# A change to a kernel

A Trainium2 kernel in raw Bass. Each change is traced through the code before it is run; then its result is given, and at the end why.

## The inputs

From the reference program:

~~~python
kernel_name = 'mk_flamingo_gated_d2_seqx_r4_cf8d42'
~~~

The reference program's inputs, by name, type and shape:

~~~text
x: float32 [16, 112, 256]
ctx_1024: float32 [16, 375, 256]
mask_BxS2_bk0: bool [16, 375]
g_xattn: float32 [2]
g_ffn: float32 [2]
L0_xattn_kv_gate: float32 []
L0_xattn_gamma_media: float32 [256]
L0_xattn_beta_media: float32 [256]
L0_xattn_gamma_lat: float32 [256]
L0_xattn_beta_lat: float32 [256]
L0_xattn_Wq: float32 [256, 512]
L0_xattn_Wk: float32 [256, 512]
L0_xattn_Wv: float32 [256, 512]
L0_xattn_Wout: float32 [512, 256]
L0_ffn_gate_w: float32 [8, 256]
L0_ffn_w1: float32 [8, 512, 256]
L0_ffn_w2: float32 [8, 256, 512]
L0_ffn_w3: float32 [8, 512, 256]
L1_xattn_g1: float32 [256]
L1_xattn_b1: float32 [256]
L1_xattn_g2: float32 [256]
L1_xattn_b2: float32 [256]
L1_xattn_Wq: float32 [256, 1024]
L1_xattn_Wkv: float32 [256, 2048]
L1_xattn_Wout: float32 [1024, 256]
L1_ffn_w1: float32 [1024, 256]
L1_ffn_conv_w: float32 [1024, 1, 3]
L1_ffn_conv_b: float32 [1024]
L1_ffn_w2: float32 [256, 1024]
~~~

## The kernel

This version passes the check below. Parts that the changes do not touch are left out, as marked.

~~~python
from contextlib import ExitStack
import concourse.bass as bass
from concourse import mybir
F32 = mybir.dt.float32
F16 = mybir.dt.float16
BF16 = mybir.dt.bfloat16
U8 = mybir.dt.uint8
I32 = mybir.dt.int32
ALU = mybir.AluOpType
ACT = mybir.ActivationFunctionType
AX = mybir.AxisListType
NSEQ, TOK, DIM = 16, 112, 256
CTX = 375
CT, CP = 3, 125
KEYS = TOK + CTX
KW = 488
KB = 2
HD = 64
EXPERTS, EB = 8, 4
FB = 8
CHUNK = 512
WSCALE = 64.0
LN_EPS = 1e-5
MASKED = 1e30
ROUND = 12582912.0
QMAX = 127.0
QMIN_SCALE = 1e-5
JITTER = 0.02
PASSES = ((0, 0), (0, 1), (1, 0))
# ... lines 30 to 32 left out
RES_CHUNKS = L0_CHUNKS + L1_CHUNKS
L1_AT = L0_CHUNKS + EXPERTS * MOE_CHUNKS
UP_WORDS, DOWN_WORDS = 4 * 2 * CHUNK, 2 * 2 * CHUNK
V_GAMMA, V_BETA, V_GLAT, V_BLAT = 0, 2, 4, 6
V_CONVW, V_CONVB = 16, 16 + 3 * FB
NVEC = V_CONVB + FB
V_GATED = NVEC
A_STEPS = 4 * NSEQ
PAIRS = A_STEPS + 8 * NSEQ
FIRST_STEP, LAST_STEP = -9, PAIRS + 21
PT_BUFS = 5
BATCHES = ((0, 6), (6, 16))
TILES = tuple((2 * TOK * (b - a) + EXPERTS * 127) // 128 for a, b in BATCHES)
SCATTERS = (3, 4)
XR_SLOTS = 10
ZERO_TILES, ZERO_FROM = (2, 3), (1, 57)
ZERO_PIECES = [[(t, min(ZERO_TILES[b], TILES[b] - t)) for t in range(0, TILES[b], ZERO_TILES[b])] for b in range(2)]
def is_pair(j):
    return 0 <= j < PAIRS
def layer_of(j):
    return 0 if j < A_STEPS else 1
def seq_of(j):
    return j // 4 if j < A_STEPS else (j - A_STEPS) // 8
def seq_of_group(g):
    return g if g < NSEQ else (g - NSEQ) // 2
def start_b(n):
    return A_STEPS + 8 * n
def batch_of(n):
    return 0 if n < BATCHES[0][1] else 1
def routed(b):
    return 4 * (BATCHES[b][1] - 1) + 10
def scatters(b):
    n0, n1 = BATCHES[b]
    return [(n, k) for n in range(n0, n1) for k in range(2)]
def first_tile_step(b):
    return routed(b) + 4 + -(-len(scatters(b)) // SCATTERS[b])
def tile(b, i):
    return i + (TILES[0] if b else 0)
def micro(j):
    found = [None, None, None]
    for b in range(2):
        i = j - first_tile_step(b)
        if 0 <= i < TILES[b]:
            found[0], found[2] = ("up", b, i, 0), ("up", b, i, 1)
        if 0 <= i - 1 < TILES[b]:
            found[1] = ("down", b, i - 1)
    return found
def slack(g):
    return 0 if g in (BATCHES[0][1] - 1, BATCHES[1][1] - 1) else 1
def combine_step(n):
    return start_b(n) - (6 if n in (BATCHES[0][0], BATCHES[1][0]) else 7)
F_STEPS = {"stats": 13, "rstd": 14, "rows": 15, "round": 16, "turn": 16, "up0": 17, "up1": 18, "sides0": 19,
           "sides1": 20, "tanh0": 19, "tanh1": 20, "act0": 20, "act1": 21, "max0": 20, "max1": 21, "rate": 22,
           "scale0": 23, "scale1": 24, "down": 26, "store": 27}
F_MIDDLE = {"stats": 13, "rstd": 14, "rows": 14, "round": 14, "turn": 15, "up0": 16, "up1": 17, "sides0": 18,
            "sides1": 19, "tanh0": 18, "tanh1": 19, "act0": 19, "act1": 20, "max0": 19, "max1": 20, "rate": 21,
            "scale0": 22, "scale1": 23, "down": 23, "store": 25}
F_QUICK = {"stats": 13, "rstd": 13, "rows": 13, "round": 13, "turn": 13, "up0": 14, "up1": 14, "sides0": 15,
           "sides1": 15, "tanh0": 15, "tanh1": 16, "act0": 16, "act1": 16, "max0": 16, "max1": 17, "rate": 17,
           "scale0": 18, "scale1": 18, "down": 20, "store": 21}
EARLY_UP, EARLY_MAX, EARLY_RATE, LATE_DOWN = ((NSEQ - 2, 0),), ((NSEQ - 2, 1),), (NSEQ - 3,), (NSEQ - 3,)
def on_vector(n, half):
    return n >= NSEQ - 2 and half == 1
def f_step(n, name):
    return start_b(n) + (F_QUICK if n >= NSEQ - 2 else F_MIDDLE if n == NSEQ - 3 else F_STEPS)[name]
def p_step(n, first, at):
    return max(4 * n + at, first)
def early(j):
    tasks = []
    for n in range(NSEQ):
        if not slack(n) and j == 4 * n + 10:
            tasks.append(("m_gate", n))
        if j == 4 * n + 9 + slack(n):
# ... lines 106 to 111 left out
    for n in range(NSEQ):
        if n not in LATE_DOWN and j == f_step(n, "down"):
            tasks.append(("f_down", n))
        for i in range(2):
# ... lines 116 to 121 left out
    for b in range(2):
        if j == routed(b) + 2:
            tasks.append(("route", b))
    for i in range(2):
# ... lines 126 to 128 left out
def late(j):
    tasks = []
    for n in range(NSEQ):
# ... lines 132 to 143 left out
        for i in range(2):
            if (n, i) not in EARLY_UP and j == f_step(n, f"up{i}"):
                tasks.append(("f_up", n, i))
        for i in range(2):
            if (n, i) not in EARLY_MAX and j == f_step(n, f"max{i}"):
                tasks.append(("f_max", n, i))
        if n in LATE_DOWN and j == f_step(n, "down"):
            tasks.append(("f_down", n))
        if n not in EARLY_RATE and j == f_step(n, "rate"):
            tasks.append(("f_rate", n))
    return tasks
EXPERT_STEP = 1
FFN_LOAD, FFN_SUM_STEP, WSUM_STEP, FFN_STEP = (52, 62), (56, 67), (59, 69), (60, 74)
L1_STEP, L1_SLOTS = 49, (4, 6, 7)
L1_ORDER = (0, 2, 4, 6, 8, 10, 1, 3, 5, 7, 9, 11, 12, 13, 14, 15)
def expert_chunks(j):
    i = j - EXPERT_STEP
    return range(3 * i // 2, 3 * (i + 1) // 2) if 0 <= 3 * i // 2 < EXPERTS * MOE_CHUNKS else range(0)
def l1_slot(c):
    return L1_SLOTS[c % len(L1_SLOTS)]
def l1_chunk(j):
    return range(j - L1_STEP, j - L1_STEP + 1) if 0 <= j - L1_STEP < L1_CHUNKS else range(0)
X0_TASKS = ("m_gate", "route", "wsum")
def ordinals():
    x0, x1 = [], []
    for j in range(FIRST_STEP, LAST_STEP + 1):
        if is_pair(j + 2):
            x0.append(("q", j + 2))
        for t in early(j):
            (x0 if t[0] in X0_TASKS else x1).append(t)
        found = micro(j)
        x0 += [m[:3] for m in found[:2] if m and m[0] == "down"]
        for t in late(j):
            (x0 if t[0] in X0_TASKS else x1).append(t)
    return {t: i + 1 for i, t in enumerate(x0)}, {t: i + 1 for i, t in enumerate(x1)}
X0_AT, X1_AT = ordinals()
def halves_in_step(j):
    return is_pair(j)
RING = 3
def ring_uses():
    uses = []
    for j in range(FIRST_STEP, LAST_STEP + 1):
        m = micro(j)
        if is_pair(j + 2):
            uses.append(("k", j + 2))
        if m[0]:
            uses.append(m[0])
        if is_pair(j):
            uses.append(("v", j))
        if m[2]:
            uses.append(m[2])
    return uses
RING_USES = ring_uses()
RING_AT = {use: i for i, use in enumerate(RING_USES)}
def build(nc, x_in, ctx_in, mask_in, weights_in, ffn_in, vectors_in, router_in, gates_in, out):
    with ExitStack() as stack:
        def sb(name, shape, dt=F32):
            return stack.enter_context(nc.sbuf_tensor(name, shape, dt))
        def ps(name):
            return stack.enter_context(nc.psum_tensor(name, [128, 512], F32))
        def sem(name):
            return stack.enter_context(nc.semaphore(name))
        def dram(name, shape, dt):
            return nc.dram_tensor(name, shape, dt, kind="Internal").ap()
# ... lines 208 to 212 left out
        W = sb("weights", [128, RES_CHUNKS * 2 * CHUNK], F16)
# ... lines 214 to 226 left out
        before = sb("earlier_token", [128, 128], F16)
# ... lines 228 to 240 left out
        X = sb("x", [TOK, NSEQ, DIM])
# ... lines 242 to 246 left out
        S = sb("scores", [TOK, 4, KEYS + 1])
        PR = sb("probs", [TOK, 4, 2, 512], F16)
        PT = [sb(f"probs_turned_{i}", [128, 8 * TOK + 16], F16) for i in range(PT_BUFS)]
        mask = sb("mask", [TOK, 2, KEYS + 1], BF16)
        mask8 = sb("mask_bytes", [TOK, CTX], U8)
        rmin = sb("score_min", [TOK, 4])
# ... lines 253 to 274 left out
        LG = sb("router_logits", [TOK, NSEQ, EXPERTS])
        R = sb("route_weights", [TOK, 2, NSEQ])
# ... lines 277 to 320 left out
        row_zeroed = sem("row_zeroed")
        stats_ready = {s: sem(f"stats_ready_{s}") for s in "PBMF"}
        rstd_ready = {s: sem(f"rstd_ready_{s}") for s in "PBMF"}
        ctx_normed, lat_normed = sem("ctx_normed"), sem("lat_normed")
        ctx_hi = {0: sem("ctx_hi_A"), 1: sem("ctx_hi_B")}
        ctx_lo = {0: sem("ctx_lo_A"), 1: sem("ctx_lo_B")}
        lat_hi = {0: sem("lat_hi_A"), 1: sem("lat_hi_B")}
        kv_ready = {0: sem("kv_ready_A"), 1: sem("kv_ready_B")}
        spilled = [sem("spilled_0"), sem("spilled_1")]
        kvb_loaded = [sem("kvb_loaded_0"), sem("kvb_loaded_1")]
        b_normed = sem("b_normed")
        q_hi = sem("q_hi")
        k_ready, k_hi, k_split = sem("k_ready"), sem("k_hi"), sem("k_split")
        v_ready, v_hi, v_split = sem("v_ready"), sem("v_hi"), sem("v_split")
        scores_ready, scores_masked = sem("scores_ready"), sem("scores_masked")
        probs_ready, probs_split = sem("probs_ready"), sem("probs_split")
        turned = [sem(f"probs_turned_{i}") for i in range(PT_BUFS)]
        values_summed, out_normed, o_hi = sem("values_summed"), sem("out_normed"), sem("o_hi")
        x0_filled, x0_drained = sem("x0_filled"), sem("x0_drained")
        x1_filled, x1_drained = sem("x1_filled"), sem("x1_drained")
        m_normed, row_hi, row_ready = sem("m_normed"), sem("row_hi"), sem("row_ready")
        chosen, route_shifted, route_exp, slots_ready = (
            sem("chosen"), sem("route_shifted"), sem("route_exp"), sem("slots_ready"))
        scattered = [sem("scattered_0"), sem("scattered_1")]
        up_loaded = [sem("up_loaded_0"), sem("up_loaded_1")]
        down_loaded = [sem("down_loaded_0"), sem("down_loaded_1")]
        xt_loaded = [sem("xt_loaded_0"), sem("xt_loaded_1")]
        up_ready, tanh_ready, gated, act_split = (
            sem("up_ready"), sem("tanh_ready"), sem("gated"), sem("act_split"))
        y_stored = [sem("y_stored_0"), sem("y_stored_1")]
        gathered, combined = sem("gathered"), sem("combined")
# ... lines 352 to 357 left out
        def w(chunk, part, col, n):
            at = (2 * chunk + part) * CHUNK + col
            return W[:, at:at + n]
        def expert_half(c, part):
            e, i = c // MOE_CHUNKS, c % MOE_CHUNKS
            if i < 4:
                return eup[:, e % 2, (2 * i + part) * CHUNK:(2 * i + part + 1) * CHUNK]
            return edown[:, e % 2, (2 * i - 8 + part) * CHUNK:(2 * i - 7 + part) * CHUNK]
        def expert_raw(c):
            e, i = c // MOE_CHUNKS, c % MOE_CHUNKS
            return raw[:, e % 2, i * CHUNK:(i + 1) * CHUNK]
        def raw4(i):
            return raw[:, (i // 4) % 2, (i % 4) * CHUNK:(i % 4 + 1) * CHUNK]
        def bank(*use):
            return bR[RING_AT[use] % RING]
        def layer_chunks(j):
            if j < A_STEPS:
                return L0_Q, L0_K, L0_V, 1
            half = (j - A_STEPS) // 4 % 2
            return L1_Q + half, L1_K + half, L1_V + half, 2
        def out_chunk(g):
            return L0_O if g < NSEQ else L1_O + 2 * ((g - NSEQ) % 2)
        def latent_vec(c, kb):
            return vec[:, c + kb:c + kb + 1], vec[:, c + KB + kb:c + KB + kb + 1]
        def turns_done(u):
            return 16 * (u // PT_BUFS + 1)
        block = stack.enter_context(nc.Block())
        STEPS = range(FIRST_STEP, LAST_STEP + 8)
        @block.sync
        def _(sp):
# ... lines 388 to 396 left out
            def zero_rows(b, t, n):
                rows = xs[b].rearrange("(p t) c -> p t c", p=128)
                zeros = xr[:, XR_SLOTS // 2:XR_SLOTS // 2 + n]
                if b:
                    sp.wait_ge(row_zeroed, 1)
                    zeros = zero_row.rearrange("p (o c) -> p o c", o=1).to_broadcast([128, n, 2 * DIM])
                sp.dma_start(rows[:, t:t + n], zeros).then_inc(rows_zeroed[b], 16)
            def load_mask(layer, n):
                sp.wait_ge(kv_ready[layer if n else 0], n if n or not layer else NSEQ)
                sp.dma_start(mask8[:], mask_in[n].to_broadcast([TOK, CTX])).then_inc(mask_loaded, 16)
            def load_rows(b, i):
                t = tile(b, i)
                if i == 0:
                    sp.wait_ge(scattered[b], 16 * len(scatters(b)))
                if t >= 2:
                    sp.wait_ge(up_ready, 2 * (t - 2) + 2)
                sp.dma_start_transpose(xT[:, t % 2], xs[b][128 * i:128 * i + 128, :])\
                    .then_inc(xt_loaded[t % 2], 16)
# ... lines 415 to 423 left out
                        sp.wait_ge(up_ready, 2 * (t - 2) + 2)
                    sp.dma_start(eup[:, t % 2], up_dram[e]).then_inc(up_loaded[t % 2], 16)
                else:
                    if t >= 2:
                        sp.wait_ge(x0_filled, X0_AT[("down",) + ((b, i - 2) if i >= 2 else (0, TILES[0] - 2 + i))])
                    sp.dma_start(edown[:, t % 2], down_dram[e]).then_inc(down_loaded[t % 2], 16)
            def store_result(b, i):
                t = tile(b, i)
                sp.wait_ge(x0_drained, X0_AT[("down", b, i)])
                sp.dma_start(ys[b][128 * i:128 * i + 128, :], yo[:, t % 2]).then_inc(y_stored[t % 2], 16)
            def turn_probs(u):
                if u >= PT_BUFS:
                    sp.wait_ge(values_summed, u - PT_BUFS + 1)
                else:
                    sp.wait_ge(zeros_set, 1)
                sp.wait_ge(probs_split, u + 1)
                sp.dma_start_transpose(PT[u % PT_BUFS][:, 0:8 * TOK].rearrange("p (j q) -> p j q", j=8),
                                       PR[:, u % 4].rearrange("p a c -> p (a c)"))\
                    .then_inc(turned[u % PT_BUFS], 16)
            for j in STEPS:
                if j == -2:
                    sp.dma_start(X[:, 6:NSEQ], x_in[6:NSEQ].rearrange("n t d -> t n d")).then_inc(x_loaded[3], 16)
                for b in range(2):
                    k, rest = divmod(j - ZERO_FROM[b], 2 - b)
                    if rest == 0 and 0 <= k < len(ZERO_PIECES[b]):
                        zero_rows(b, *ZERO_PIECES[b][k])
                if (j - 3) % 4 == 0 and 0 < (j + 5) // 4 < NSEQ:
                    load_mask(0, (j + 5) // 4)
                for n in range(NSEQ):
                    if j == start_b(n) - 6:
                        load_mask(1, n)
                for b in range(2):
                    i = j - first_tile_step(b)
                    if i == -2:
                        load_expert(b, 0, 0)
# ... lines 459 to 466 left out
                for n in range(NSEQ):
                    if j == f_step(n, "store"):
                        sp.wait_ge(out_ready, n + 1)
                        sp.dma_start(out[n], X[:, n]).then_inc(stored, 16)
                if is_pair(j):
                    for u in (2 * j, 2 * j + 1):
                        turn_probs(u)
                for b in range(2):
                    i = j - first_tile_step(b)
                    if 0 <= i - 1 < TILES[b]:
                        store_result(b, i - 1)
            sp.wait_ge(stored, 16 * NSEQ)
        @block.gpsimd
        def _(pool):
# ... lines 481 to 508 left out
            def after(instruction):
                own[0] += 1
                instruction.then_inc(pool_own, 1)
                pool.wait_ge(pool_own, own[0])
            def rstd(stage, n, cols):
                m, r = mv[stage], rs[stage]
                pool.wait_ge(stats_ready[stage], n + 1)
                after(pool.tensor_tensor(r[:, 0:cols], m[:, 0:cols, 1], growth[:, 0:cols], ALU.mult))
                after(pool.tensor_tensor(r[:, 0:cols], r[:, 0:cols], bias[:, 0:cols], ALU.add))
                pool.tensor_tensor(r[:, 0:cols], r[:, 0:cols], minus_half[:, 0:cols], ALU.pow)\
                    .then_inc(rstd_ready[stage], 1)
            def split_context(n, kb, layer):
                pool.wait_ge(x1_drained, X1_AT[("p_turn", n, kb)])
                if n == 0 and kb == 0:
                    pool.wait_ge(vectors_loaded, 48)
                c = 8 * layer + kb
                after(pool.tensor_scalar(aff[:, 0:CTX], rawT[:, kb], vec[:, c + V_GAMMA:c + V_GAMMA + 1],
                                         vec[:, c + V_BETA:c + V_BETA + 1], ALU.mult, ALU.add))
                pool.wait_ge(ctx_hi[layer], 2 * n + kb + 1)
                pool.tensor_tensor(kv[layer][:, n % 2, kb, 1, TOK:KEYS], aff[:, 0:CTX],
                                   kv[layer][:, n % 2, kb, 0, TOK:KEYS], ALU.subtract)\
                    .then_inc(ctx_lo[layer], 1)
                pool.wait_ge(ctx_lo[layer], 2 * n + kb + 1)
            def split_latents(layer, n):
# ... lines 533 to 546 left out
                for i, (lo, hi, _) in enumerate(places):
                    last = pool.tensor_tensor(lo, affl[:, i], hi, ALU.subtract)
                after(last)
                a, b = (MASKED, 0.0) if layer == 0 else (-MASKED, MASKED)
                if n >= 2 or layer:
                    used = 2 * (4 * (n - 2) + 4) if layer == 0 else 2 * max(A_STEPS, start_b(n - 1))
                    if layer and n < 2:
                        used = 2 * (A_STEPS - 4 * (1 - n))
                    pool.wait_ge(scores_masked, used)
                pool.wait_ge(mask_loaded, 16 * (layer * NSEQ + n + 1))
                pool.tensor_scalar(mask[:, n % 2, TOK:KEYS], mask8[:], a, b, ALU.mult, ALU.add)\
                    .then_inc(kv_ready[layer], 1)
            def split_row(n):
                pool.wait_ge(row_hi, n + 1)
                slot = n % XR_SLOTS
                pool.tensor_tensor(xr[0:TOK, slot, DIM:2 * DIM], xnm[:], xr[0:TOK, slot, 0:DIM],
                                   ALU.subtract).then_inc(row_ready, 1)
            def split_probs(u):
                pool.wait_ge(probs_ready, u + 1)
                pool.tensor_tensor(PR[:, u % 4, 1, 0:KEYS], S[:, u % 4, 0:KEYS],
                                   PR[:, u % 4, 0, 0:KEYS], ALU.subtract).then_inc(probs_split, 1)
            def split_hidden(b, i, half):
                t = tile(b, i)
                h = 2 * t + half
                f = act[:, h % 2].rearrange("p (m t) -> p m t", m=2)
                if t >= 2:
                    pool.wait_ge(x0_filled, X0_AT[("down",) + ((b, i - 2) if i >= 2 else (0, TILES[0] - 2 + i))])
                pool.wait_ge(gated, h + 1)
                after(pool.tensor_copy(aT[:, t % 2, 0, 2 * half:2 * half + 2], f))
                pool.tensor_tensor(aT[:, t % 2, 1, 2 * half:2 * half + 2], f,
                                   aT[:, t % 2, 0, 2 * half:2 * half + 2], ALU.subtract).then_inc(act_split, 1)
            def scatter(b, n, k):
                if (n, k) == scatters(b)[0]:
                    pool.wait_ge(slots_ready, b + 1)
                    pool.wait_ge(rows_zeroed[b], 16 * len(ZERO_PIECES[b]))
                pool.wait_ge(row_ready, n + 1)
                pool.indirect_dma_start(
                    xs[b], bass.IndirectOffsetOnAxis(ap=idx[:, k, n:n + 1], axis=0),
                    xr[0:TOK, n % XR_SLOTS], None).then_inc(scattered[b], 16)
# ... lines 586 to 612 left out
            def f_scale(n, j):
                h = hacts[n % 2][:, 4 * j:4 * j + 4, :]
                pool.wait_ge(x1_drained, X1_AT[("f_rate", n)])
                after(pool.tensor_tensor(h, h, rate2.rearrange("p (o t) -> p o t", o=1).to_broadcast([128, 4, TOK]),
                                         ALU.mult))
                after(pool.tensor_scalar(h, h, ROUND, None, ALU.add))
            def f_round(n):
                if n:
                    pool.wait_ge(x1_filled, X1_AT[("f_down", n - 1)])
                m = slice(0, FB // 2 if on_vector(n, 1) else FB)
                pool.tensor_scalar(q2T[:, m], hacts[n % 2][:, m], ROUND, None, ALU.subtract).then_inc(q2_ready, 1)
            pool.wait_ge(zeros_set, 1)
            for j in STEPS:
# ... lines 626 to 655 left out
                        split_latents(1, t[1])
                for n in range(NSEQ):
                    for i in range(2):
                        if not on_vector(n, i) and j == f_step(n, f"sides{i}"):
                            conv_sides(n, i)
                    for i in range(2):
                        if not on_vector(n, i) and j == f_step(n, f"scale{i}"):
                            f_scale(n, i)
                            if i == 1 or on_vector(n, 1):
                                f_round(n)
                if is_pair(j):
                    split_probs(2 * j)
                m = micro(j)[0]
                if m:
                    split_hidden(m[1], m[2], m[3])
                if is_pair(j):
                    split_probs(2 * j + 1)
                for b in range(2):
                    first = SCATTERS[b] * (j - routed(b) - 3)
                    for n, k in scatters(b)[max(first, 0):max(first + SCATTERS[b], 0)]:
                        scatter(b, n, k)
                for n in range(NSEQ):
                    if j == combine_step(n) - (1 if n in (BATCHES[0][0], BATCHES[1][0]) else 2):
                        gather(n)
        @block.scalar
        def _(act_e):
            def load_raw(r, at, n, src, col):
                act_e.dma_start(raw[:, at, 0:n * CHUNK], src[:, col * CHUNK:(col + n) * CHUNK])\
                    .then_inc(raw_loaded[at], 16)
            act_e.wait_ge(ctx_loaded[0], 16)
            load_raw(0, 0, 4, weights_in, 0)
# ... lines 687 to 689 left out
            def load_context(n):
                if n >= 2:
                    act_e.wait_ge(x1_filled, X1_AT[("p_turn", n - 2, 1)])
                act_e.dma_start(ctxb[0:CP, n % 2], ctx_in[n].rearrange("(t p) d -> p t d", p=CP))\
                    .then_inc(ctx_loaded[n % 2], 16)
            def spill_context(n):
                act_e.wait_ge(ctx_lo[1], 2 * n + 2)
                act_e.dma_start(kv_dram[n], kv[1][:, n % 2, :, :, TOK:KEYS]).then_inc(spilled[n % 2], 16)
            def reload_context(n):
                if n < 2:
                    act_e.wait_ge(spilled[n % 2], 16 * (NSEQ // 2))
                else:
                    act_e.wait_ge(v_ready, start_b(n - 1))
                act_e.dma_start(kv[1][:, n % 2, :, :, TOK:KEYS], kv_dram[n]).then_inc(kvb_loaded[n % 2], 16)
            def load_weights(j):
                if j == -3:
# ... lines 706 to 732 left out
            def round_chunk(c):
                if c % 4 == 0:
                    act_e.wait_ge(raw_loaded[c // 4], 16)
                act_e.activation(w(c, 0, 0, CHUNK), raw4(c), ACT.Copy, scale=WSCALE).then_inc(l0_hi, 1)
            def round_expert(c):
                e = c // MOE_CHUNKS
                if c % MOE_CHUNKS == 0:
                    act_e.wait_ge(raw_loaded[e % 2], 16 * (1 + e // 2 + 1))
                    if e >= 2:
                        act_e.wait_ge(ex_stored[e % 2], 32 * (e // 2))
                act_e.activation(expert_half(c, 0), expert_raw(c), ACT.Copy, scale=WSCALE).then_inc(ex_hi, 1)
            def round_l1_chunk(c):
                act_e.wait_ge(l1_loaded[c % len(L1_SLOTS)], 16 * (c // len(L1_SLOTS) + 1))
                act_e.activation(w(L0_CHUNKS + L1_ORDER[c], 0, 0, CHUNK), raw4(l1_slot(c)), ACT.Copy, scale=WSCALE).then_inc(l1_hi, 1)
            def exp(u):
                g = u // 8
                act_e.wait_ge(scores_masked, u + 1)
                if u % 8 == 0 and g >= 2:
                    act_e.wait_ge(out_normed, g - 1)
                act_e.activation(S[:, u % 4, 0:KEYS], S[:, u % 4, 0:KEYS], ACT.Exp,
                                 bias=rmin[:, u % 4:u % 4 + 1], scale=-1.0,
                                 accum_out=rsum[:, g % 2, u % 8:u % 8 + 1])
            def round_probs(u):
                if u >= 4:
                    act_e.wait_ge(turned[(u - 4) % PT_BUFS], turns_done(u - 4))
                act_e.activation(PR[:, u % 4, 0, 0:KEYS], S[:, u % 4, 0:KEYS], ACT.Copy).then_inc(probs_ready, 1)
            def round_q(j):
                act_e.wait_ge(x0_filled, X0_AT[("q", j)])
                if j >= 2:
                    act_e.wait_ge(scores_ready, 2 * (j - 1))
                act_e.activation(qT[:, j % 2, 0, :], bX0[:, 0:TOK], ACT.Copy, scale=-0.125 / WSCALE)\
                    .then_inc(q_hi, 1)
            def round_k(j):
                act_e.wait_ge(k_ready, j + 1)
                if j >= 2:
                    act_e.wait_ge(scores_ready, 2 * (j - 1))
                act_e.activation(kT[:, j % 2, 0, :], bank("k", j)[:, 0:KW], ACT.Copy, scale=1 / WSCALE)\
                    .then_inc(k_hi, 1)
            def round_v(j):
                act_e.wait_ge(v_ready, j + 1)
                if j >= 2:
                    act_e.wait_ge(values_summed, 2 * (j - 1))
                act_e.activation(vN[:, j % 2, 0], bank("v", j)[:].rearrange("p (t d) -> p t d", t=4), ACT.Copy,
                                 scale=1 / WSCALE).then_inc(v_hi, 1)
            def round_hidden(b, i, half):
                h = 2 * tile(b, i) + half
                act_e.wait_ge(up_ready, h + 1)
                if h >= 2:
                    act_e.wait_ge(act_split, h - 1)
                act_e.activation(act[:, h % 2], bank("up", b, i, half)[:, 0:256], ACT.Tanh, scale=0.5 / WSCALE)\
                    .then_inc(tanh_ready, 1)
            def copy_result(b, i):
                t = tile(b, i)
                act_e.wait_ge(x0_filled, X0_AT[("down", b, i)])
                if t >= 2:
                    act_e.wait_ge(y_stored[t % 2], 16 * (t // 2))
                act_e.activation(yo[:, t % 2], bX0[:, 0:DIM], ACT.Copy).then_inc(x0_drained, 1)
            def part(task):
                name, n = task[0], task[1]
                if name == "p_turn":
                    kb = task[2]
                    act_e.wait_ge(x1_drained, X1_AT[task])
                    if n >= 2:
                        act_e.wait_ge(spilled[n % 2], 16 * (n // 2))
                    act_e.activation(kv[1][:, n % 2, kb, 0, TOK:KEYS], rawT[:, kb], ACT.Identity,
                                     scale=vec[:, 8 + kb + V_GAMMA:9 + kb + V_GAMMA],
                                     bias=vec[:, 8 + kb + V_BETA:9 + kb + V_BETA]).then_inc(ctx_hi[1], 1)
# ... lines 800 to 822 left out
            def round_context(n):
                if n >= 2:
                    act_e.wait_ge(v_ready, 4 * (n - 1))
                for kb in range(KB):
                    act_e.wait_ge(x1_drained, X1_AT[("p_turn", n, kb)])
                    act_e.activation(kv[0][:, n % 2, kb, 0, TOK:KEYS], rawT[:, kb], ACT.Identity,
                                     scale=vec[:, kb + V_GAMMA:kb + V_GAMMA + 1],
                                     bias=vec[:, kb + V_BETA:kb + V_BETA + 1]).then_inc(ctx_hi[0], 1)
            def round_latents(n):
                act_e.wait_ge(x1_drained, X1_AT[("p_lat", n)])
                if n == 0:
                    act_e.wait_ge(gates_scaled, 1)
                for dst, c in ((latq[:, n % 2], V_GLAT), (kv[0][:, n % 2, :, :, 0:TOK], V_GATED)):
                    for kb in range(KB):
                        scale, shift = latent_vec(c, kb)
                        last = act_e.activation(dst[:, kb, 0], latT[:, kb], ACT.Identity, scale=scale, bias=shift)
                last.then_inc(lat_hi[0], 1)
            def conv(n, j):
                act_e.wait_ge(x1_drained, X1_AT[("f_up", n, j)])
                for i in range(4):
                    b = 4 * j + i
                    last = act_e.activation(hacts[n % 2][:, b, :], hpads[j][:, i, 0:TOK], ACT.Identity,
                                            scale=vec[:, V_CONVW + b:V_CONVW + b + 1],
                                            bias=vec[:, V_CONVB + b:V_CONVB + b + 1])
                last.then_inc(conv_begun, 1)
            def conv_tanh(n, j):
                if on_vector(n, j):
                    act_e.wait_ge(conv_last, n - NSEQ + 3)
                else:
                    act_e.wait_ge(conv_done, 2 * n + j + (0 if n == NSEQ - 1 else 1))
                act_e.activation(hpads[j][:, :, 1:TOK + 1], hacts[n % 2][:, 4 * j:4 * j + 4, :], ACT.Tanh, scale=0.5)\
                    .then_inc(ffn_tanh, 1)
            act_e.wait_ge(zeros_set, 1)
            for j in STEPS:
# ... lines 857 to 868 left out
                m = micro(j)
                if is_pair(j - 1) and not halves_in_step(j - 1):
                    round_v(j - 1)
                if is_pair(j + 2):
# ... lines 873 to 919 left out
        def _(pe):
            pe.wait_ge(consts_set, 1)
            pe.wait_ge(zeros_set, 1)
            def ring_free(*use):
                i = RING_AT[use] - RING
                if i < 0:
                    return
                last = RING_USES[i]
                if last[0] == "k":
                    pe.wait_ge(k_split, last[1] + 1)
                elif last[0] == "v":
                    pe.wait_ge(v_split, last[1] + 1)
                else:
                    pe.wait_ge(gated, 2 * tile(last[1], last[2]) + last[3] + 1)
            def scores(j):
                pe.wait_ge(x0_drained, X0_AT[("q", j)])
                pe.wait_ge(k_split, j + 1)
                pe.wait_ge(scores_masked, 2 * j)
                for n, (a, b) in enumerate(PASSES):
                    for h in range(2):
                        r = slice(HD * h, HD * h + HD)
                        last = pe.matmul(bS[h][0:TOK, 0:KW], qT[r, j % 2, a, :], kT[r, j % 2, b, :],
                                         start=n == 0, stop=n == 2)
                        if n == 2:
                            last.then_inc(scores_ready, 1)
            def proj_q(j):
                layer, n = layer_of(j), seq_of(j)
                wq, _, _, step = layer_chunks(j)
                pe.wait_ge(x0_drained, X0_AT[("q", j)] - 1)
                i = 0
                for kb in range(KB):
                    for a, b in PASSES:
                        rhs = latq[:, n % 2, kb, b, :] if layer == 0 else kv[1][:, n % 2, kb, b, 0:TOK]
                        last = pe.matmul(bX0[:, 0:TOK], w(wq + kb * step, a, 128 * (j % 4), 128), rhs,
                                         start=i == 0, stop=i == 5)
                        i += 1
                last.then_inc(x0_filled, 1)
            def proj_k(j):
                layer, n = layer_of(j), seq_of(j)
                _, wk, _, step = layer_chunks(j)
                ring_free("k", j)
                bK = bank("k", j)
                i = 0
                for kb in range(KB):
                    for a, b in PASSES:
                        last = pe.matmul(bK[:, 0:KW], w(wk + kb * step, a, 128 * (j % 4), 128),
                                         kv[layer][:, n % 2, kb, b, 0:KW], start=i == 0, stop=i == 5)
                        i += 1
                last.then_inc(k_ready, 1)
# ... lines 969 to 983 left out
            def sum_values(j):
                pe.wait_ge(v_split, j + 1)
                for h in range(2):
                    u = 2 * j + h
                    if u % 8 == 0:
                        pe.wait_ge(out_normed, u // 8)
                    pe.wait_ge(turned[u % PT_BUFS], turns_done(u))
                    i = 0
                    col = HD * (u % 8)
# ... lines 993 to 1030 left out
            def expert(m):
                if m and m[0] == "up":
                    up(m[1], m[2], m[3])
                elif m:
                    down(m[1], m[2])
# ... lines 1036 to 1138 left out
            for j in STEPS:
# ... lines 1140 to 1147 left out
                if j == A_STEPS + 4:
                    pe.wait_ge(l1_split, 12)
                if is_pair(j):
                    scores(j)
                if is_pair(j + 2):
                    layer, n = layer_of(j + 2), seq_of(j + 2)
                    if j + 2 == 0:
# ... lines 1155 to 1163 left out
                for t in early(j):
                    part(t)
                if is_pair(j):
                    proj_v(j)
                expert(m[1])
                if is_pair(j - 2):
                    sum_values(j - 2)
                for t in late(j):
# ... lines 1172 to 1174 left out
        def _(dve):
            dve.memset(PR[:, :, :, KEYS:512], 0.0)
            for t in PT:
                dve.memset(t[:, 8 * TOK:8 * TOK + 16], 0.0)
            for t in (kv[0], kv[1]):
                for i in range(2):
                    dve.memset(t[:, i, :, :, KEYS:512], 0.0)
            dve.memset(xr[:], 0.0)
            dve.memset(wabs[:], 0.0)
            dve.memset(mask[:, :, 0:TOK], 0.0).then_inc(zeros_set, 1)
            dve.wait_ge(consts_set, 1)
            def scale_gates():
                dve.wait_ge(gates_ready, 1)
                dve.tensor_scalar(tgs[:], tgate[:], 1 / WSCALE, None, ALU.mult)
                dve.tensor_scalar(vec[:, V_GATED:V_GATED + 2 * KB], vec[:, V_GLAT:V_GLAT + 2 * KB], gates[:, 4:5],
                                  None, ALU.mult).then_inc(gates_scaled, 1)
                dve.drain()
            def split_chunk(c):
                dve.wait_ge(l0_hi, c + 1)
                dve.scalar_tensor_tensor(w(c, 1, 0, CHUNK), raw4(c), WSCALE, w(c, 0, 0, CHUNK), ALU.mult,
                                         ALU.subtract).then_inc(l0_split, 1)
            def split_expert(c):
                dve.wait_ge(ex_hi, c + 1)
                dve.scalar_tensor_tensor(expert_half(c, 1), expert_raw(c), WSCALE, expert_half(c, 0), ALU.mult,
                                         ALU.subtract).then_inc(ex_split, 1)
            def split_l1_chunk(c):
                dve.wait_ge(l1_hi, c + 1)
                at = L0_CHUNKS + L1_ORDER[c]
                dve.scalar_tensor_tensor(w(at, 1, 0, CHUNK), raw4(l1_slot(c)), WSCALE, w(at, 0, 0, CHUNK),
                                         ALU.mult, ALU.subtract)\
                    .then_inc(l1_split, 1)
            def quantise_ffn_weights(j):
# ... lines 1207 to 1214 left out
                                dve.tensor_reduce(wtot[:], wabs[:].rearrange("p (m c) -> p m c", m=2), AX.X, ALU.add)\
                                    .then_inc(wsum_ready, 1)
                for i in range(2):
                    c = j - FFN_STEP[i]
                    if not 0 <= c < 4:
                        continue
                    chunk, at = raw4(c), (4 * i + c) * CHUNK
                    dve.tensor_scalar(chunk, chunk, winv[:, i:i + 1], ROUND, ALU.mult, ALU.add)
                    dve.drain()
                    dve.tensor_scalar(chunk, chunk, ROUND, -1.0, ALU.subtract, ALU.max)
                    dve.drain()
                    dve.tensor_scalar(wffn[:, at:at + CHUNK], chunk, 1.0, None, ALU.min).then_inc(ffn_rounded, 1)
            def mask_scores(u):
                dve.wait_ge(scores_ready, u + 1)
                if u >= 4:
                    dve.wait_ge(probs_split, u - 3)
                m = seq_of(u // 2) % 2
                dve.tensor_tensor_reduce(out=S[:, u % 4, 0:KEYS], in0=bS[u % 2][0:TOK, 0:KEYS],
                                         in1=mask[:, m, 0:KEYS], scale=1.0, scalar=3.0e38,
                                         op0=ALU.add, op1=ALU.min,
                                         accum_out=rmin[:, u % 4:u % 4 + 1]).then_inc(scores_masked, 1)
            def split_q(j):
                dve.wait_ge(q_hi, j + 1)
                dve.scalar_tensor_tensor(qT[:, j % 2, 1, :], bX0[:, 0:TOK], -0.125 / WSCALE, qT[:, j % 2, 0, :],
                                         ALU.mult, ALU.subtract).then_inc(x0_drained, 1)
            def split_k(j):
                dve.wait_ge(k_hi, j + 1)
                dve.scalar_tensor_tensor(kT[:, j % 2, 1, :], bank("k", j)[:, 0:KW], 1 / WSCALE, kT[:, j % 2, 0, :],
                                         ALU.mult, ALU.subtract).then_inc(k_split, 1)
            def split_v(j):
                dve.wait_ge(v_hi, j + 1)
                dve.scalar_tensor_tensor(vN[:, j % 2, 1].rearrange("p t d -> p (t d)"), bank("v", j)[:], 1 / WSCALE,
                                         vN[:, j % 2, 0].rearrange("p t d -> p (t d)"),
                                         ALU.mult, ALU.subtract).then_inc(v_split, 1)
            def norm_out(g):
                dve.wait_ge(values_summed, 8 * g + 8)
                if g:
                    dve.wait_ge(x1_filled, X1_AT[("o_turn", g - 1)])
                dve.reciprocal(rinv[:], rsum[:, g % 2])
                dve.drain()
                dve.tensor_tensor(wide[:].rearrange("p (h d) -> p h d", h=8),
                                  bO[0:TOK, :].rearrange("p (h d) -> p h d", h=8),
                                  rinv[:].rearrange("p (h o) -> p h o", o=1).to_broadcast([TOK, 8, HD]),
                                  ALU.mult).then_inc(out_normed, 1)
            def stats(stage, n):
                at = 4 + "MBF".index(stage)
                dve.bn_stats(bn[0:TOK, at, :], X[:, n])
                dve.drain()
                dve.bn_aggr(mv[stage][0:TOK, 0, :], bn[0:TOK, at, :]).then_inc(stats_ready[stage], 1)
            def p_norm_context(n):
                dve.wait_ge(ctx_loaded[n % 2], 16 * (n // 2 + 1))
                for t in range(CT):
                    dve.bn_stats(bn[0:CP, t, :], ctxb[0:CP, n % 2, t, :])
            def p_norm_rest(n):
                if n in (0, 1, 2, 6):
                    dve.wait_ge(x_loaded[min(n, 3)], 16)
                dve.bn_stats(bn[0:TOK, CT, :], X[:, n])
                dve.drain()
                for t in range(CT):
                    dve.bn_aggr(mv["P"][0:CP, t, :], bn[0:CP, t, :])
                dve.bn_aggr(mv["P"][0:TOK, CT, :], bn[0:TOK, CT, :]).then_inc(stats_ready["P"], 1)
            def p_apply(n):
                dve.wait_ge(rstd_ready["P"], n + 1)
                r = rs["P"]
                for t in range(CT):
                    last = dve.tensor_scalar(ctxb[0:CP, n % 2, t, :], ctxb[0:CP, n % 2, t, :],
                                             mv["P"][0:CP, t, 0:1], r[0:CP, t:t + 1], ALU.subtract, ALU.mult)
                last.then_inc(ctx_normed, 1)
                if n:
                    dve.wait_ge(x1_filled, X1_AT[("p_lat", n - 1)])
                dve.tensor_scalar(xn[:], X[:, n], mv["P"][0:TOK, CT, 0:1], r[0:TOK, CT:CT + 1],
                                  ALU.subtract, ALU.mult).then_inc(lat_normed, 1)
            def apply_x(stage, n, dst):
                dve.wait_ge(rstd_ready[stage], n + 1)
                return dve.tensor_scalar(dst, X[:, n], mv[stage][0:TOK, 0, 0:1], rs[stage][0:TOK, 0:1],
                                         ALU.subtract, ALU.mult)
            def m_apply(n):
                if n:
                    dve.wait_ge(x1_filled, X1_AT[("m_turn", n - 1)])
                    dve.wait_ge(row_ready, n)
                apply_x("M", n, xnm[:]).then_inc(m_normed, 1)
            def b_apply(n):
                dve.wait_ge(x1_filled, X1_AT[("b_lat", n - 1) if n else ("p_lat", NSEQ - 1)])
                apply_x("B", n, xn[:]).then_inc(b_normed, 1)
            def combine(n):
                dve.wait_ge(gathered, 32 * (n + 1))
                for k in range(2):
                    last = dve.scalar_tensor_tensor(X[:, n], yg[:, k], R[:, k, n:n + 1], X[:, n],
                                                    ALU.mult, ALU.add)
                    dve.drain()
                dve.memset(rinv[0:1, 0:1], 0.0).then_inc(combined, 1)
                dve.drain()
            def spread(v, nb):
                return v[:, 0:nb].rearrange("p (n o) -> p n o", o=1).to_broadcast([TOK, nb, EXPERTS])
            def choose_experts(b, i):
# ... lines 1310 to 1318 left out
                dve.tensor_tensor(t1, src, spread(top, nb), ALU.is_equal)
                dve.tensor_tensor(ex, lg, spread(top, nb), ALU.subtract)
                dve.scalar_tensor_tensor(keep, lg, -1.0, spread(top, nb), ALU.mult, ALU.max)
                dve.drain()
# ... lines 1323 to 1338 left out
            def place_rows(b):
# ... lines 1340 to 1350 left out
                dve.drain()
                dve.tensor_scalar(tiles, each, ROUND, None, ALU.subtract)
                dve.drain()
                c8 = cmp_[:, 0:EXPERTS]
# ... lines 1355 to 1397 left out
            def gate_hidden(b, i, half):
                h = 2 * tile(b, i) + half
                a = act[:, h % 2]
                bH = bank("up", b, i, half)
                dve.wait_ge(tanh_ready, h + 1)
                dve.scalar_tensor_tensor(a, a, 1.0, bH[:, 0:256], ALU.add, ALU.mult)
                dve.drain()
                dve.scalar_tensor_tensor(a, a, 0.5 / (WSCALE * WSCALE), bH[:, 256:512], ALU.mult, ALU.mult)\
                    .then_inc(gated, 1)
# ... lines 1407 to 1420 left out
            def f_round_rows(n):
                dve.tensor_scalar(xnf, xnf, fs[:, 1:2], ROUND, ALU.mult, ALU.add)
                dve.drain()
                dve.tensor_scalar(xqh, xnf, ROUND, None, ALU.subtract).then_inc(xq_ready, 1)
            def conv_sides(n, j):
                dve.wait_ge(conv_begun, 2 * n + j + 1)
                for tap in (1, 2):
                    if tap == 2:
                        dve.drain()
                    for i in range(4):
                        b = 4 * j + i
                        c = V_CONVW + FB * tap + b
                        last = dve.scalar_tensor_tensor(hacts[n % 2][:, b, :], hpads[j][:, i, tap:tap + TOK],
                                                        vec[:, c:c + 1], hacts[n % 2][:, b, :], ALU.mult, ALU.add)
                last.then_inc(conv_last, 1)
            def f_scale(n, j):
                h = hacts[n % 2][:, 4 * j:4 * j + 4, :]
                dve.tensor_tensor(h, h, rate2.rearrange("p (o t) -> p o t", o=1).to_broadcast([128, 4, TOK]), ALU.mult)
                dve.drain()
                dve.tensor_scalar(h, h, ROUND, None, ALU.add)
                dve.drain()
                dve.wait_ge(x1_filled, X1_AT[("f_down", n - 1)])
                dve.tensor_scalar(q2T[:, 4 * j:4 * j + 4], h, ROUND, None, ALU.subtract).then_inc(q2_last, 1)
            def f_act(n, j):
                dve.wait_ge(ffn_tanh, 2 * n + j + 1)
                dve.scalar_tensor_tensor(hacts[n % 2][:, 4 * j:4 * j + 4, :], hpads[j][:, :, 1:TOK + 1], 1.0,
                                         hacts[n % 2][:, 4 * j:4 * j + 4, :], ALU.add, ALU.mult).then_inc(ffn_act, 1)
                dve.drain()
            def part(task):
# ... lines 1450 to 1466 left out
                elif name == "o_turn":
                    dve.wait_ge(o_hi, n + 1)
                    dve.tensor_tensor(oT[:, 1], bX1[:, 0:4 * TOK].rearrange("p (m t) -> p m t", m=4),
                                      oT[:, 0], ALU.subtract).then_inc(x1_drained, 1)
                elif name == "o_proj":
                    i = seq_of_group(n)
# ... lines 1473 to 1522 left out
            for j in STEPS:
                m = micro(j)
                if is_pair(j):
                    mask_scores(2 * j)
                    mask_scores(2 * j + 1)
                if is_pair(j + 1) and not halves_in_step(j - 1):
                    split_k(j + 1)
                for t in late(j - 1):
                    part(t)
                for g in range(PAIRS // 4):
                    if slack(g) and j == 4 * g + 6:
                        norm_out(g)
                if is_pair(j + 2):
                    split_q(j + 2)
                if is_pair(j - 1) and not halves_in_step(j - 1):
                    split_v(j - 1)
                for n in range(NSEQ):
# ... lines 1540 to 1584 left out
                        stats("M", n)
                    if j == 4 * n + 8 + slack(n):
                        m_apply(n)
                for b in range(2):
                    if j in (routed(b), routed(b) + 1):
                        choose_experts(b, j - routed(b))
                    if j == routed(b) + 2:
                        place_rows(b)
                    if j == routed(b) + 3:
                        weigh_experts(b)
                if halves_in_step(j) and is_pair(j + 2):
                    split_k(j + 2)
                for g in range(PAIRS // 4):
                    if not slack(g) and j == 4 * g + 5:
                        norm_out(g)
                if halves_in_step(j):
                    split_v(j)
                if m[2]:
                    gate_hidden(m[2][1], m[2][2], m[2][3])
def kernel(x, ctx_1024, mask_BxS2_bk0, g_xattn, g_ffn, L0_xattn_kv_gate, L0_xattn_gamma_media,
           L0_xattn_beta_media, L0_xattn_gamma_lat, L0_xattn_beta_lat, L0_xattn_Wq, L0_xattn_Wk,
           L0_xattn_Wv, L0_xattn_Wout, L0_ffn_gate_w, L0_ffn_w1, L0_ffn_w2, L0_ffn_w3, L1_xattn_g1,
           L1_xattn_b1, L1_xattn_g2, L1_xattn_b2, L1_xattn_Wq, L1_xattn_Wkv, L1_xattn_Wout,
           L1_ffn_w1, L1_ffn_conv_w, L1_ffn_conv_b, L1_ffn_w2):
    import numpy as np
    import concourse.bacc as bacc
    from concourse.bass_utils import run_bass_kernel_spmd
    arr = np.asarray
    def rows(m):
        m = arr(m)
        return m.reshape(m.shape[0] // 128, 128, m.shape[1]).transpose(1, 0, 2)
    def flat(m):
        return rows(m).reshape(128, -1)
# ... lines 1618 to 1626 left out
    def cols(v):
        v = arr(v)
        return v.reshape(-1, 128).T
# ... lines 1630 to 1642 left out
    args = [nc.dram_tensor(k, v.shape, mybir.dt.from_np(v.dtype), kind="ExternalInput").ap()
            for k, v in arrays.items()]
    out = nc.dram_tensor("out_y", (NSEQ, TOK, DIM), F32, kind="ExternalOutput").ap()
# ... lines 1646 to 1649 left out
~~~

## The check

Each version is built for the chip and then run in the instruction-level simulator with its race detector on. The run must end, and the outputs must be finite and agree with the reference within bounds. A version can fail by a data race, a semaphore race, a deadlock, NaN or inf, wrong values, a read of memory that it has not written, or a refusal by the build. The simulator fills memory that was never written with NaN and refuses most reads of bytes that still belong to an earlier tile.

## Change 1, to the kernel above

~~~diff
--- before.py
+++ after.py
@@ -163,6 +163,7 @@
     return L1_SLOTS[c % len(L1_SLOTS)]
 def l1_chunk(j):
     return range(j - L1_STEP, j - L1_STEP + 1) if 0 <= j - L1_STEP < L1_CHUNKS else range(0)
+VECTOR_SPLITS = range(routed(1) + 3, first_tile_step(1))
 X0_TASKS = ("m_gate", "route", "wsum")
 def ordinals():
     x0, x1 = [], []
@@ -333,7 +334,7 @@
         k_ready, k_hi, k_split = sem("k_ready"), sem("k_hi"), sem("k_split")
         v_ready, v_hi, v_split = sem("v_ready"), sem("v_hi"), sem("v_split")
         scores_ready, scores_masked = sem("scores_ready"), sem("scores_masked")
-        probs_ready, probs_split = sem("probs_ready"), sem("probs_split")
+        probs_ready, probs_split = sem("probs_ready"), [sem("probs_split_0"), sem("probs_split_1")]
         turned = [sem(f"probs_turned_{i}") for i in range(PT_BUFS)]
         values_summed, out_normed, o_hi = sem("values_summed"), sem("out_normed"), sem("o_hi")
         x0_filled, x0_drained = sem("x0_filled"), sem("x0_drained")
@@ -436,7 +437,7 @@
                     sp.wait_ge(values_summed, u - PT_BUFS + 1)
                 else:
                     sp.wait_ge(zeros_set, 1)
-                sp.wait_ge(probs_split, u + 1)
+                sp.wait_ge(probs_split[u % 2], u // 2 + 1)
                 sp.dma_start_transpose(PT[u % PT_BUFS][:, 0:8 * TOK].rearrange("p (j q) -> p j q", j=8),
                                        PR[:, u % 4].rearrange("p a c -> p (a c)"))\
                     .then_inc(turned[u % PT_BUFS], 16)
@@ -564,7 +565,7 @@
             def split_probs(u):
                 pool.wait_ge(probs_ready, u + 1)
                 pool.tensor_tensor(PR[:, u % 4, 1, 0:KEYS], S[:, u % 4, 0:KEYS],
-                                   PR[:, u % 4, 0, 0:KEYS], ALU.subtract).then_inc(probs_split, 1)
+                                   PR[:, u % 4, 0, 0:KEYS], ALU.subtract).then_inc(probs_split[u % 2], 1)
             def split_hidden(b, i, half):
                 t = tile(b, i)
                 h = 2 * t + half
@@ -668,7 +669,7 @@
                 m = micro(j)[0]
                 if m:
                     split_hidden(m[1], m[2], m[3])
-                if is_pair(j):
+                if is_pair(j) and j not in VECTOR_SPLITS:
                     split_probs(2 * j + 1)
                 for b in range(2):
                     first = SCATTERS[b] * (j - routed(b) - 3)
@@ -1227,12 +1228,16 @@
             def mask_scores(u):
                 dve.wait_ge(scores_ready, u + 1)
                 if u >= 4:
-                    dve.wait_ge(probs_split, u - 3)
+                    dve.wait_ge(probs_split[u % 2], (u - 4) // 2 + 1)
                 m = seq_of(u // 2) % 2
                 dve.tensor_tensor_reduce(out=S[:, u % 4, 0:KEYS], in0=bS[u % 2][0:TOK, 0:KEYS],
                                          in1=mask[:, m, 0:KEYS], scale=1.0, scalar=3.0e38,
                                          op0=ALU.add, op1=ALU.min,
                                          accum_out=rmin[:, u % 4:u % 4 + 1]).then_inc(scores_masked, 1)
+            def split_probs(u):
+                dve.wait_ge(probs_ready, u + 1)
+                dve.tensor_tensor(PR[:, u % 4, 1, 0:KEYS], S[:, u % 4, 0:KEYS], PR[:, u % 4, 0, 0:KEYS],
+                                  ALU.subtract).then_inc(probs_split[u % 2], 1)
             def split_q(j):
                 dve.wait_ge(q_hi, j + 1)
                 dve.scalar_tensor_tensor(qT[:, j % 2, 1, :], bX0[:, 0:TOK], -0.125 / WSCALE, qT[:, j % 2, 0, :],
@@ -1597,6 +1602,8 @@
                 for g in range(PAIRS // 4):
                     if not slack(g) and j == 4 * g + 5:
                         norm_out(g)
+                if is_pair(j) and j in VECTOR_SPLITS:
+                    split_probs(2 * j + 1)
                 if halves_in_step(j):
                     split_v(j)
                 if m[2]:
~~~

### Trace

1. The diff, hunk by hunk.
- `VECTOR_SPLITS = range(routed(1) + 3, first_tile_step(1))` is new at module level.
- `probs_split` becomes a list of two semaphores, one per parity of u.
- `turn_probs` on SP waits on `probs_split[u % 2]` for `u // 2 + 1`.
- Pool's `split_probs` increments `probs_split[u % 2]`.
- Pool skips `split_probs(2 * j + 1)` for j in the range.
- `mask_scores` waits on the parity semaphore for `(u - 4) // 2 + 1`.
- The DVE gains its own `split_probs`, touching `S` and `PR` slot u % 4.
- The DVE loop calls it for 2j+1, after `norm_out` and before `split_v(j)`.

2. The range. `routed(1)` = 4 * 15 + 10 = 70. `scatters(1)` has 20 entries at four a step, so 5 steps. `first_tile_step(1)` = 70 + 4 + 5 = 79. The range is 73 to 78, and the moved units are u = 147, 149, 151, 153, 155, 157. All are pairs, since PAIRS = 192. `routed` and `first_tile_step` are defined earlier, so the names resolve. Each odd u in these steps is split exactly once.

3. Counts. For even u, 0, 2, 4 give values 1, 2, 3; u = 146 gives 74. For odd u, 1 gives 1, 145 gives 73, 147 gives 74, 157 gives 79, 159 gives 80. The last, u = 383, gives 192. `mask_scores(4)` waits `[0] >= 1`, the increment of u = 0; `mask_scores(149)` waits `[1] >= 73`, meant to be u = 145. `mask_scores(383)` waits 190, meant for u = 379. The totals agree, so no wait is unreachable by count.

4. Operand legality. The DVE instruction takes `S[:, u % 4, 0:KEYS]` in F32 and `PR[:, u % 4, 0, 0:KEYS]` in F16, and writes F16 to `PR[:, u % 4, 1, 0:KEYS]`. All are SBUF, 112 partitions, 487 elements. The Trainium skill's page on VectorE names a hang where two SBUF inputs start in different quadrants; both tensors are whole-partition slices of [TOK, ...] tensors. The type and shape match what Pool was given. The bytes of `PR` columns 487 to 511 are still zeroed by the first memset.

5. Is the data ready for the moved instruction? `dve.wait_ge(probs_ready, u + 1)` follows Act's `round_probs(u)`, which itself follows `exp(u)` on the in-order Act queue. The wait was the same on Pool. `round_probs(u)` waits for `turned[(u - 4) % PT_BUFS]`, so the transpose that last read this `PR` slot is finished before the split writes part 1. Closed.

6. Could the DVE block itself? At j = 73 it waits for `probs_ready >= 148`. That needs `mask_scores(147)`, issued earlier in the same DVE step, and the turn of u = 143. The turn of 143 needs `values_summed >= 139`, from `sum_values(69)` in PE step 71, whose `v_split` came in DVE step 69. `exp(144)` needs `out_normed >= 17`, given by `norm_out(16)` at j = 70. `exp(152)` at pair 76 needs 18, given by `norm_out(17)` at j = 74. No cycle is printed. The scalar loop's order is left out, so this rests on the printed functions.

7. Who increments `probs_split[0]`? Pool alone, in program order. Those waits keep a single source and close.

8. Who increments `probs_split[1]`? Pool through u = 145, the DVE for 147 to 157, then Pool again from 159. Inside the DVE run the order is queue order. The two handovers remain: 145 to 147, and 157 to 159.

9. The handover at the end. In Pool step 79, `micro(79)[0]` is ("up", 1, 0, 0). `split_hidden` stands between `split_probs(158)` and `split_probs(159)` and waits on `gated` for h = 2 * 18 + 0 = 36, so `gated >= 37`. That increment comes from `gate_hidden(1, 0, 0)` on the DVE. Its call is in the omitted part of the DVE loop, but its tile starts at step 79, whereas the split of 157 is in step 78. Pool's 80th increment is therefore behind the DVE's 79th, as far as the printed steps place it.

10. The handover at the start. Must Pool's split of 145 finish before the DVE's split of 147 increments? The latter waits for `probs_ready >= 148`. Act's `round_probs(147)` waits for the turn of 143. `mask_scores(147)` waits for `[1] >= 72`, which is u = 143. `mask_scores(146)` waits for `[0] >= 72`, u = 142. None names 145. Act may have rounded 144 to 147 while Pool still works on 144.

11. Another chain through step 73? `split_q(75)` and `split_k(75)` follow PE projections of sequence 1, whose latents serve pairs from 72 on. `combine(2)` is at 80 - 7 = 73 and waits for `gathered >= 96`; Pool issues `gather(2)` in step 71, ahead of 145. `sum_values(71)` needs turns 142 and 143. Batch 0 tiles end at step 56, so no `split_hidden` joins the queues here; the scatters of step 73 make Pool wait on the DVE (`slots_ready`), the wrong direction. `weigh_experts` and DVE lines 1540 to 1584 are left out and no guess is made at them.

12. The consequence. With 72 increments made, the DVE's for 147 can arrive first and bring the value to 73. SP's `wait_ge(probs_split[1], 73)` for `turn_probs(145)` can then pass on the wrong increment, and the transpose may read a half-written `PR` slot 1. Likewise `mask_scores(149)` waits for 73, which the DVE's own increment may satisfy, and it overwrites `S` slot 1 while Pool may be reading it for 145. Even if Pool arrives first, the increment of 147 has no order against SP's wait for 73: `round_probs(147)` needs only turn 143.

13. Weighing. Spaces, types, counts and the closing handover show no fault. The opening handover leaves a semaphore with two unordered sources and a wait that either can meet. The possible data races on `PR` and `S` stem from it and come after the ambiguous increment. The usual schedule may give correct values, but the race detector works on order. The forecast is a semaphore race on `probs_split_1` near steps 72 to 74, with the reservation that an omitted DVE wait could order it.

Verdict before the run: it fails with a semaphore race (chance of passing: 30 in 100).

### Result

The version failed with a semaphore race.

~~~text
SemaphoreRace: DVE (I-32493) increments semaphore 170:probs_split_1 from 73 to 74 and is not ordered after SP (I-1170)'s wait for it >= 73, which can be met by Pool (I-4219) (incremented it to 73) and also by this update: on hardware the wait may pass after either.
~~~

## Trying a fix

Step 12 found this: the DVE's increment of `probs_split_1` from 73 to 74, the split of u = 147, is unordered against SP's wait for 73 in `turn_probs(145)`, which Pool's split of u = 145 meets. Each engine needs its own semaphore, and each waiter the splitting engine's count.

~~~diff
--- before.py
+++ after.py
@@ -165,4 +165,7 @@
     return range(j - L1_STEP, j - L1_STEP + 1) if 0 <= j - L1_STEP < L1_CHUNKS else range(0)
 VECTOR_SPLITS = range(routed(1) + 3, first_tile_step(1))
+def split_at(u):
+    moved = [v for v in range(u + 1) if v % 2 and v // 2 in VECTOR_SPLITS]
+    return (1, len(moved)) if u in moved else (0, u + 1 - len(moved))
 X0_TASKS = ("m_gate", "route", "wsum")
 def ordinals():
@@ -438,5 +441,6 @@
                 else:
                     sp.wait_ge(zeros_set, 1)
-                sp.wait_ge(probs_split[u % 2], u // 2 + 1)
+                by, count = split_at(u)
+                sp.wait_ge(probs_split[by], count)
                 sp.dma_start_transpose(PT[u % PT_BUFS][:, 0:8 * TOK].rearrange("p (j q) -> p j q", j=8),
                                        PR[:, u % 4].rearrange("p a c -> p (a c)"))\
@@ -566,5 +570,5 @@
                 pool.wait_ge(probs_ready, u + 1)
                 pool.tensor_tensor(PR[:, u % 4, 1, 0:KEYS], S[:, u % 4, 0:KEYS],
-                                   PR[:, u % 4, 0, 0:KEYS], ALU.subtract).then_inc(probs_split[u % 2], 1)
+                                   PR[:, u % 4, 0, 0:KEYS], ALU.subtract).then_inc(probs_split[0], 1)
             def split_hidden(b, i, half):
                 t = tile(b, i)
@@ -1229,5 +1233,6 @@
                 dve.wait_ge(scores_ready, u + 1)
                 if u >= 4:
-                    dve.wait_ge(probs_split[u % 2], (u - 4) // 2 + 1)
+                    by, count = split_at(u - 4)
+                    dve.wait_ge(probs_split[by], count)
                 m = seq_of(u // 2) % 2
                 dve.tensor_tensor_reduce(out=S[:, u % 4, 0:KEYS], in0=bS[u % 2][0:TOK, 0:KEYS],
@@ -1238,5 +1243,5 @@
                 dve.wait_ge(probs_ready, u + 1)
                 dve.tensor_tensor(PR[:, u % 4, 1, 0:KEYS], S[:, u % 4, 0:KEYS], PR[:, u % 4, 0, 0:KEYS],
-                                  ALU.subtract).then_inc(probs_split[u % 2], 1)
+                                  ALU.subtract).then_inc(probs_split[1], 1)
             def split_q(j):
                 dve.wait_ge(q_hi, j + 1)
~~~

Semaphore 0 now belongs to Pool and semaphore 1 to the DVE, so every increment follows the earlier ones in queue order. The counts are 146 for u = 145, 1 for 147, 148 for 148, 6 for 157 and 154 for 159. No semaphore is added. The new risk is a miscount at a handover, which these values exclude. A cycle through the left-out scalar loop or left-out DVE waits could still show after u = 147, but the printed order makes that unlikely. Chance of passing: 88 in 100.

The patched version passed the check.

The pass bears out the cause: with one incrementing engine per semaphore, no race or deadlock appears in the run. The patched version was not run on a chip. The patch cures the fault. Each wait still waits for the split it was meant for, and the six moved units stay on the DVE. Separate semaphores are one cure but not a need, as the try puts it: ordering the DVE's split of u = 147 after Pool's split of u = 145 would also meet the rule at this handover. Given up is the change's numbering by parity. The cut at both handovers was tested together, so neither is proven alone.

## Why change 1 failed

The rule, for a `>=` wait on compute increments of 1: an increment that the wait did not count must be ordered after that wait, or after the increments that the wait counted. The printed path to the DVE's first split is `probs_ready`, then `round_probs(147)` and `mask_scores(147)`, which reach back to the turn and split of u = 143. It has neither order.

In the simulated run Pool arrived first. By the code's arithmetic, a chip on which the DVE got ahead could let the wait pass with u = 145 unfinished, and the transpose could read a half-written `PR` slot 1 (not run). In the earlier kernel, Pool alone incremented `probs_split`, in unit order.

The trace in hindsight. The forecast was right. Steps 10 and 12 decided it, and both hold: the first finds no wait on u = 145 in the path to the split of 147, and the second adds the missing order against SP's wait.

The closing handover in step 9 needs no more than it gives. Pool's 80th increment behind the DVE's 79th is enough for that pair, because an increment ordered after the counted ones is safe even without an order against the wait. The `gate_hidden` call behind it is left out, so that handover is likely closed, not shown to be.

Steps 6 and 11 also lean on left-out lines. The result settles the reservation in step 13 about an omitted DVE wait: none orders this pair.

To carry over. When part of a semaphore's compute increments of 1 moves to another engine, check at each handover, in and out, every `>=` wait that does not count the new engine's first increment: that increment must be ordered after the wait, or after the increments that the wait counts. For such compute increments, order after the old engine's last one is enough for all of these `>=` waits. A semaphore for each engine, with its own counts, removes the question.
